# A change to a kernel

A Trainium2 kernel in raw Bass for eight cores. Each change is traced through the code before it is run; then its result is given, and at the end why.

## The inputs

From the reference program:

~~~python
kernel_name = 'mk_seq_postln_d1_jaxref_2048_a02b2d'
def setup_inputs(seed: int = 0):
    np.random.seed(seed)
    _w = jnp.asarray
    def _L0_attn_setup():
        import jax, jax.numpy as jnp
        import numpy as np
        B, S, D, H = (4, 2048, 2048, 16)
        DH = D // H
        key = jax.random.key(seed)
        ks = jax.random.split(key, 11)
        p = 0.02
        return {'x': jax.random.normal(ks[0], (B, S, D), jnp.float32), 'Wq': jax.random.normal(ks[1], (D, D), jnp.float32) * p, 'bq': jax.random.normal(ks[2], (D,), jnp.float32) * p, 'Wk': jax.random.normal(ks[3], (D, D), jnp.float32) * p, 'bk': jax.random.normal(ks[4], (D,), jnp.float32) * p, 'Wv': jax.random.normal(ks[5], (D, D), jnp.float32) * p, 'bv': jax.random.normal(ks[6], (D,), jnp.float32) * p, 'Wo': jax.random.normal(ks[7], (D, D), jnp.float32) * p, 'bo': jax.random.normal(ks[8], (D,), jnp.float32) * p, 'spiral_weight': jax.random.normal(ks[9], (H,), jnp.float32), 'helix_rotation': jax.random.normal(ks[10], (D,), jnp.float32)}
    _L0_attn_in = _L0_attn_setup()
    def _L0_ffn_setup():
        import jax, jax.numpy as jnp
        import numpy as np
        L, N, E, H, K = (2048, 8, 2048, 8192, 8)
        key = jax.random.key(seed)
        ks = jax.random.split(key, 6)
        return {'x': jax.random.normal(ks[0], (L, N, E), dtype=jnp.float32), 'proj1': jax.random.normal(ks[1], (H, E), dtype=jnp.float32) * 0.02, 'proj1_bias': jax.random.normal(ks[2], (H,), dtype=jnp.float32) * 0.02, 'proj2': jax.random.normal(ks[3], (E, H), dtype=jnp.float32) * 0.02, 'proj2_bias': jax.random.normal(ks[4], (E,), dtype=jnp.float32) * 0.02, 'gate_w': jax.random.normal(ks[5], (E, K), dtype=jnp.float32)}
    _L0_ffn_in = _L0_ffn_setup()
    _d = {
        "L0_attn_x": _L0_attn_in["x"],
        "L0_attn_Wq": _L0_attn_in["Wq"],
        "L0_attn_bq": _L0_attn_in["bq"],
        "L0_attn_Wk": _L0_attn_in["Wk"],
        "L0_attn_bk": _L0_attn_in["bk"],
        "L0_attn_Wv": _L0_attn_in["Wv"],
        "L0_attn_bv": _L0_attn_in["bv"],
        "L0_attn_Wo": _L0_attn_in["Wo"],
        "L0_attn_bo": _L0_attn_in["bo"],
        "L0_attn_spiral_weight": _L0_attn_in["spiral_weight"],
        "L0_attn_helix_rotation": _L0_attn_in["helix_rotation"],
        "L0_ffn_proj1": _L0_ffn_in["proj1"],
        "L0_ffn_proj1_bias": _L0_ffn_in["proj1_bias"],
        "L0_ffn_proj2": _L0_ffn_in["proj2"],
        "L0_ffn_proj2_bias": _L0_ffn_in["proj2_bias"],
        "L0_ffn_gate_w": _L0_ffn_in["gate_w"],
    }
    _x0 = _d["L0_attn_x"]
    _d["L0_attn_x"] = jax.random.normal(jax.random.fold_in(jax.random.key(seed), 1), (4, 2048, 2048), dtype=_x0.dtype)
    del _x0
    return _d
~~~

## The kernel

This version passes the check below. Parts that the changes do not touch are left out, as marked.

~~~python
import contextlib
import math
import numpy as np
import ml_dtypes
import concourse.bass as bass
import concourse.mybir as mybir
from concourse.bass_utils import run_bass_kernel_spmd
F32 = mybir.dt.float32
BF16 = mybir.dt.bfloat16
AF = mybir.ActivationFunctionType
ALU = mybir.AluOpType
AX = mybir.AxisListType
BF = ml_dtypes.bfloat16
PI = math.pi
RSQRT_DH = 1.0 / math.sqrt(128.0)
EPS = 1e-5
NRING = 6
G_P2 = 64
def ring(n):
    return n % NRING
def ring_full(n):
    return 16 * (n // NRING + 1)
def jobs(h):
    return 10 if h < 13 else 6 if h < 15 else 0
def per_step(h):
    return 10 if h < 13 else 8
def norm_step(h):
    return 12 if h < 13 else 13
def turn(h, tc):
    return 18 * h - (h > 0) + tc + (h > 0 and tc > 2) + (h < 15 and tc > norm_step(h))
WO_DONE = [(1, 2, 3, 4)] * 2 + [(3, 4, 1, 2)] + [(1, 2, 3, 4)] * 5
TR_BANK = [4, 6, 0, 4, 0, 4, 0, 4]
def build():
    nc = bass.Bass("TRN2", target_bir_lowering=False)
    xtc = nc.dram_tensor("xtc", [16, 128, 2048], F32, kind="ExternalInput").ap()
    xn = nc.dram_tensor("xn", [1024, 2048], F32, kind="ExternalInput").ap()
    wqt = nc.dram_tensor("wqt", [16, 128, 2048], F32, kind="ExternalInput").ap()
    wkt = nc.dram_tensor("wkt", [16, 128, 2048], F32, kind="ExternalInput").ap()
    wvc = nc.dram_tensor("wvc", [16, 128, 2048], F32, kind="ExternalInput").ap()
    won = nc.dram_tensor("won", [16, 128, 2048], F32, kind="ExternalInput").ap()
    p1t = nc.dram_tensor("p1t", [64, 128, 2048], F32, kind="ExternalInput").ap()
    p2n = nc.dram_tensor("p2n", [4, 16, 128, 2048], F32, kind="ExternalInput").ap()
    bvr = nc.dram_tensor("bvr", [1, 2048], F32, kind="ExternalInput").ap()
    bor = nc.dram_tensor("bor", [1, 2048], F32, kind="ExternalInput").ap()
    b2r = nc.dram_tensor("b2r", [1, 2048], F32, kind="ExternalInput").ap()
    b1b = nc.dram_tensor("b1b", [128, 64], F32, kind="ExternalInput").ap()
    consts = nc.dram_tensor("consts", [128, 72], F32, kind="ExternalInput").ap()
    ident = nc.dram_tensor("ident", [128, 128], BF16, kind="ExternalInput").ap()
    x1_scr = nc.dram_tensor("x1_scr", [1024, 2048], F32, kind="Internal").ap()
    r2_scr = nc.dram_tensor("r2_scr", [1024, 512], F32, kind="Internal").ap()
    out = nc.dram_tensor("out", [1024, 2048], F32, kind="ExternalOutput").ap()
    with contextlib.ExitStack() as ctx:
        def sbuf(name, shape, dt, **kw):
            return ctx.enter_context(nc.sbuf_tensor(name, shape, dt, **kw))
        def sem(name):
            return ctx.enter_context(nc.semaphore(name))
        H = sbuf("H", [128, 65536], BF16, is_transpose_dest=True)
        X = sbuf("X", [128, 16384], BF16)
        W = sbuf("W", [128, NRING * 2048], BF16)
        wslab = [W[:, i * 2048:(i + 1) * 2048] for i in range(NRING)]
        b2_bc = sbuf("b2_bc", [128, 2048], F32)
        bo_bc = sbuf("bo_bc", [128, 2048], F32)
        ident_sb = sbuf("ident_sb", [128, 128], BF16)
        ln_st = [sbuf(f"ln_st{i}", [128, 24], F32) for i in range(8)]
        ln_mv = [sbuf(f"ln_mv{i}", [128, 2], F32) for i in range(8)]
        ln_sd = [sbuf(f"ln_sd{i}", [128, 1], F32) for i in range(8)]
        ln_rs = [sbuf(f"ln_rs{i}", [128, 1], F32) for i in range(8)]
        ln_nm = [sbuf(f"ln_nm{i}", [128, 1], F32) for i in range(8)]
        eps_sb = sbuf("eps_sb", [128, 1], F32)
        pool_a = [H[:, 49152 + i * 1024:49152 + (i + 1) * 1024] for i in range(16)]
# ... lines 71 to 74 left out
        rec = X[:, 11264:13312].bitcast(F32)
        avraw = X[:, 13312:15360].bitcast(F32)
        sq_q = X[:, 15360:16384]
# ... lines 78 to 81 left out
        xb = [H[:, 16384 + i * 4096:20480 + i * 4096].bitcast(F32) for i in range(3)]
# ... lines 83 to 104 left out
        b1_sb = sbuf("b1_sb", [128, 64], F32)
        ones_sq_sb = sbuf("ones_sq_sb", [128, 128], BF16)
        onesf_sb = sbuf("onesf_sb", [128, 128], F32)
        nmax = sbuf("nmax", [128, 2], F32)
# ... lines 109 to 115 left out
        ps = ctx.enter_context(nc.psum_tensor("ps", [128, 4096], F32))
        bank = [ps[:, i * 512:(i + 1) * 512] for i in range(8)]
        pair = [ps[:, 0:1024], ps[:, 1024:2048]]
        ps_av = ps[:, 2048:3072]
        s_bias, s_late = sem("s_bias"), sem("s_late")
        s_bo = sem("s_bo")
        s_bv = [sem("s_bv0"), sem("s_bv1")]
        s_b2 = sem("s_b2")
        s_x = [sem(f"s_x{i}") for i in range(16)]
        s_wk, s_wq = sem("s_wk"), sem("s_wq")
        s_wv = [sem(f"s_wv{i}") for i in range(4)]
        s_w = [sem(f"s_w{i}") for i in range(NRING)]
        s_wo = [sem(f"s_wo{i}") for i in range(16)]
        s_wl = [sem(f"s_wl{i}") for i in range(4)]
        s_xb = [sem(f"s_xb{i}") for i in range(3)]
# ... lines 131 to 135 left out
        pe_k, pe_q, pe_v = sem("pe_k"), sem("pe_q"), sem("pe_v")
        pe_nsum, pe_nall = sem("pe_nsum"), sem("pe_nall")
        pe_sc, pe_av, pe_den = sem("pe_sc"), sem("pe_av"), sem("pe_den")
        pe_wo, pe_tr = sem("pe_wo"), sem("pe_tr")
        pe_f1, pe_p2, pe_f2 = sem("pe_f1"), sem("pe_p2"), sem("pe_f2")
        a_trig, a_k, a_q = sem("a_trig"), sem("a_k"), sem("a_q")
        a_ksq, a_qsq, a_exp = sem("a_ksq"), sem("a_qsq"), sem("a_exp")
        a_av, a_den = sem("a_av"), sem("a_den")
        a_sd1, a_x1 = sem("a_sd1"), sem("a_x1")
        a_xt, a_gelu, a_sd2 = sem("a_xt"), sem("a_gelu"), sem("a_sd2")
        a_out = sem("a_out")
        d_trig, d_const, d_v = sem("d_trig"), sem("d_const"), sem("d_v")
        d_nsel, d_nprod = sem("d_nsel"), sem("d_nprod")
        d_acc, d_hl, d_norm = sem("d_acc"), sem("d_hl"), sem("d_norm")
        d_r1 = sem("d_r1")
# ... lines 151 to 155 left out
        def x_t(c, i):
            return H[:, c * 8192 + i * 512:c * 8192 + (i + 1) * 512]
        def v_blk(c, b):
            o = 32768 + (c % 2) * 8192 + b * 512
            return H[:, o:o + 512]
        def half(i, n=1024):
            return slice(i * n, (i + 1) * n)
        block = ctx.enter_context(nc.Block())
        @block.sync
        def _(e):
            e.dma_start(out=consts_sb[:], in_=consts[:]).then_inc(s_bias, 16)
            for c in range(4):
                if c == 1:
                    e.wait_ge(d_v, 8)
                    e.dma_start(out=b1_sb[:], in_=b1b[:]).then_inc(s_late, 16)
                    e.dma_start(out=ident_sb[:], in_=ident[:]).then_inc(s_late, 16)
                    e.dma_start(out=bo_bc[:], in_=bor.to_broadcast([128, 2048]),
                                ).then_inc(s_bo, 16)
                if c >= 2:
                    e.wait_ge(d_v, 16 * (c - 1))
# ... lines 176 to 178 left out
            e.wait_ge(pe_v, 64)
            e.wait_ge(pe_q, 32)
            e.wait_ge(pe_sc, 248)
            for s in range(3):
                e.dma_start(out=xb[s], in_=xn[s * 128:(s + 1) * 128, :]).then_inc(s_xb[s], 16)
            e.wait_ge(d_v, 64)
            e.wait_ge(pe_den, 16)
            e.dma_start(out=b2_bc[:], in_=b2r.to_broadcast([128, 2048])).then_inc(s_b2, 16)
            for s in range(8):
                e.wait_ge(a_x1, s + 1)
                e.dma_start(out=x1_scr[s * 128:(s + 1) * 128, :],
                            in_=xb[s % 3]).then_inc(s_x1w[s % 3], 16)
                if s + 3 < 8:
                    e.wait_ge(s_x1w[s % 3], 16 * (s // 3 + 1))
                    e.dma_start(out=xb[s % 3],
                                in_=xn[(s + 3) * 128:(s + 4) * 128, :],
                                ).then_inc(s_xb[s % 3], 16)
            e.wait_ge(s_x1w[0], 48)
            e.wait_ge(s_x1w[1], 48)
            e.wait_ge(s_x1w[2], 32)
            def x1_load(n):
                p, s = divmod(n, 8)
                e.dma_start(out=x1ld[n % 4],
                            in_=x1_scr[s * 128:(s + 1) * 128, half(p, 512)],
                            ).then_inc(s_x1r[n % 4], 16)
# ... lines 204 to 231 left out
        def _(e):
            def load(dst, src, done):
                e.dma_start(out=dst, in_=src, max_dma_last_dim=8192).then_inc(done, 16)
            load(wslab[0], wkt[0], s_wk)
            for g in range(4):
                load(H[:, half(g, 2048)], xtc[g], s_x[g])
# ... lines 238 to 271 left out
            def slab(n, src):
                load(wslab[ring(n)], src, s_w[ring(n)])
# ... lines 274 to 296 left out
        def _(t):
            def k_mm(c, i, b):
                return t.matmul(bank[b], wslab[0][:, half(i, 128)], x_t(c, i),
                                start=(i == 0), stop=(i == 15))
            def q_mm(c, i, b):
                return t.matmul(bank[b], wslab[1][:, half(i, 128)], x_t(c, i),
                                start=(i == 0), stop=(i == 15))
            def v_mm(blk, i, b):
                return t.matmul(bank[b], x_t(blk // 4, i)[:, half(blk % 4, 128)],
                                wslab[2 + i // 4][:, half(i % 4, 512)],
                                start=(i == 0), stop=(i == 15))
            def norm_sums(h, dst):
                t.wait_ge(a_ksq, 2 * (h + 1))
                t.wait_ge(a_qsq, h + 1)
                for c in range(4):
                    t.matmul(dst[32 * c:32 * c + 32, 0:512], ones_sq_sb[:, 0:32],
                             hl[:, half(c, 512)], start=True, stop=True)
                for c in range(2):
                    ins = t.matmul(dst[64 * c:64 * c + 64, 512:1024],
                                   ones_sq_sb[:, 0:64], sq_q[:, half(c, 512)],
                                   start=True, stop=True)
                ins.then_inc(pe_nsum, 1)
            def norm_all(h, dst):
                t.wait_ge(d_nsel, h + 1)
                t.matmul(dst[:, 0:8], onesf_sb[:], nsel[:], start=True,
                         stop=True).then_inc(pe_nall, 1)
            for g in range(4):
                t.wait_ge(s_x[g], 16)
                if g == 0:
                    t.wait_ge(s_wk, 16)
# ... lines 327 to 340 left out
            for g in range(4):
# ... lines 342 to 350 left out
                for b, to in ((4, 0), (5, 2), (6, 3), (7, 1)):
# ... lines 352 to 360 left out
                    if g == 3:
                        ins.then_inc(pe_v, 1)
            def k_job(c, b):
                for i in range(16):
                    if i % 4 == 0:
                        t.wait_ge(s_x[4 * c + i // 4], 16)
                    ins = k_mm(c, i, b)
                ins.then_inc(pe_k, 1)
            def v_job(blk, b):
                for i in range(16):
                    ins = v_mm(blk, i, b)
                ins.then_inc(pe_v, 1)
            t.wait_ge(d_v, 3)
            k_job(2, 4)
            t.wait_ge(d_v, 4)
            v_job(8, 5)
            t.wait_ge(a_k, 3)
            v_job(9, 4)
            t.wait_ge(d_v, 9)
            k_job(3, 5)
            t.wait_ge(d_v, 10)
            v_job(10, 4)
            t.wait_ge(d_v, 7)
            norm_sums(0, pair[1])
            t.wait_ge(a_k, 4)
            v_job(11, 5)
            norm_all(0, pair[1])
            t.wait_ge(s_late, 32)
            def filler(h, u):
                j, i = divmod(u, 16)
                b = 6 + j % 2
                if i == 0:
                    if j < 2:
                        if h == 0:
                            t.wait_ge((a_k, a_q)[j], 2)
                        elif h <= 13:
                            t.wait_ge(d_v, 4 * h + 11 + j)
                        else:
                            t.wait_ge(a_q, 2 * h + 1 + j)
                    elif j < 6:
                        t.wait_ge(a_k, 4 * (h + 1) + j - 1)
                    elif j < 8:
                        t.wait_ge(a_q, 2 * (h + 1) + j - 5)
                    else:
                        t.wait_ge(d_v, 4 * h + j + 5)
                if u == 0:
                    t.wait_ge(s_wk, 16 * (h + 2))
                if u == 64:
                    t.wait_ge(s_wq, 16 * (h + 2))
                if j == 6 and h % 4 == 1 and i % 4 == 0:
                    t.wait_ge(s_wv[i // 4], 16 * (h // 4 + 2))
                if j < 4:
                    ins = k_mm(j, i, b)
                elif j < 6:
                    ins = q_mm(j - 4, i, b)
                else:
                    ins = v_mm((12 + 4 * h + j - 6) % 16, i, b)
                if i == 15:
                    ins.then_inc(pe_k if j < 4 else pe_q if j < 6 else pe_v, 1)
            def fill(h, u0, u1):
                for u in range(u0, min(u1, 16 * jobs(h))):
                    filler(h, u)
            def p_v(n):
                h, tc = divmod(n, 16)
                t.wait_ge(a_exp, n + 1)
                if tc == 0 and h > 0:
                    t.wait_ge(a_av, h)
                if h % 4 == 0 and tc in (0, 12, 13, 14, 15):
                    t.wait_ge(d_v, 4 * h + max(12, tc + 1))
                for sc in range(2):
                    ins = t.matmul(bank[4 + sc], v_blk(h // 4, tc)[:, half(h % 4, 128)],
                                   pbuf[n % 3][:, half(sc, 512)],
                                   start=(tc == 0), stop=(tc == 15))
                ins.then_inc(pe_av, 1)
            def denom(h, dst):
                t.wait_ge(d_hl, h + 1)
                for sc in range(2):
                    for part in range(2):
                        ins = t.matmul(dst[:, half(sc, 512)], ones_sq_sb[:],
                                       hl[:, half(2 * part + sc, 512)],
                                       start=(part == 0), stop=(part == 1))
                ins.then_inc(pe_den, 1)
            def wo_ready(d):
                t.wait_ge(s_wo[d], 16)
                t.wait_ge(d_norm, d + 1)
            def wo_mm(s, d, c):
                ins = t.matmul(bank[s * 4 + c], pool_a[d][:, half(s, 128)],
                               wo_sb[d][:, half(c, 512)], start=(d == 0), stop=(d == 15))
                if d == 15:
                    ins.then_inc(pe_wo, 1)
            for h in range(16):
                t.wait_ge(a_k, 4 * (h + 1))
                t.wait_ge(a_q, 2 * (h + 1))
                for tc in range(16):
# ... lines 455 to 476 left out
                    if tc == 2 and h > 0:
                        t.wait_ge(a_exp, n)
                        denom(h - 1, pair[(k + 1) % 2])
                    if tc == norm_step(h) and h < 15:
                        t.wait_ge(a_exp, n)
                        norm_sums(h + 1, pair[(k + 1) % 2])
                    if tc == norm_step(h) + 1 and h < 15:
# ... lines 484 to 486 left out
                    if h == 15 and tc >= 2:
# ... lines 488 to 492 left out
                    if n > 0:
                        p_v(n - 1)
                    fill(h, u + per_step(h) // 2, u + per_step(h))
            p_v(255)
            def transposes(s, b0):
                t.wait_ge(d_x1bf, s + 1)
                for k in range(2):
                    dst = bank[b0 + k].bitcast(BF16)
                    for i in range(8):
                        c = (k * 8 + i) * 128
                        ins = t.transpose(dst[:, i * 128:(i + 1) * 128],
                                          x1bf[s % 2][:, c:c + 128], ident_sb[:])
                    ins.then_inc(pe_tr, 1)
            t.wait_ge(a_av, 16)
            for d in range(8):
                for c in (0, 1):
                    wo_mm(1, d, c)
            t.wait_ge(a_exp, 255)
            denom(15, pair[(turn(15, 15) + 1) % 2])
            for d in range(8, 14):
                for c in (0, 1):
                    wo_mm(1, d, c)
            t.wait_ge(a_exp, 256)
            t.wait_ge(a_den, 16)
            for d in range(14):
                for c in range(4):
# ... lines 519 to 524 left out
            for s in range(2, 8):
                for c in ((2, 3, 0, 1) if s == 2 else range(4)):
                    b = (s % 2) * 4 + c
                    t.wait_ge(d_r1, 4 * (s - 2) + c + 1)
                    if s == 2 and c == 1:
                        t.wait_ge(d_r1, 6)
                        transposes(0, 4)
                    if s == 3 and c % 2 == 0:
                        t.wait_ge(a_xt, 2 + c)
                    if s > 3 and c == 0:
                        t.wait_ge(a_xt, 2 * (s - 1))
                    for d in range(16):
                        ins = t.matmul(bank[b], pool_a[d][:, half(s, 128)],
                                       wo_sb[d][:, half(c, 512)],
                                       start=(d == 0), stop=(d == 15))
                    ins.then_inc(pe_wo, 1)
                    if s == 2 and c == 1:
                        t.wait_ge(d_r1, 8)
                        transposes(1, 6)
                    if s > 2 and c == 1:
                        transposes(s - 1, TR_BANK[s - 1])
            def f1(ho, c, b):
                for i in range(16):
                    ins = t.matmul(bank[b], wslab[ring(ho)][:, half(i, 128)],
                                   X[:, i * 1024 + c * 512:i * 1024 + (c + 1) * 512],
                                   start=(i == 0), stop=(i == 15))
                return ins
            t.wait_ge(s_w[0], ring_full(0))
            t.wait_ge(a_xt, 14)
            f1(0, 0, 0)
            t.wait_ge(s_w[1], ring_full(1))
            f1(1, 0, 2)
            t.wait_ge(d_r1, 32)
            transposes(7, TR_BANK[7])
            t.wait_ge(a_xt, 16)
            f1(0, 1, 1).then_inc(pe_f1, 1)
            f1(1, 1, 3).then_inc(pe_f1, 1)
            for ho in range(2, 64):
                b0 = 2 * (ho % 4)
                t.wait_ge(s_w[ring(ho)], ring_full(ho))
                if ho >= 4:
                    t.wait_ge(a_gelu, ho - 3)
                for i in range(16):
                    for c in range(2):
                        ins = t.matmul(bank[b0 + c], wslab[ring(ho)][:, half(i, 128)],
                                       X[:, i * 1024 + c * 512:i * 1024 + (c + 1) * 512],
                                       start=(i == 0), stop=(i == 15))
                ins.then_inc(pe_f1, 1)
            for p in range(4):
                groups = ([[2 * i, 2 * i + 1] for i in range(8)] if p < 3 else
# ... lines 575 to 601 left out
        def _(a):
# ... lines 603 to 608 left out
            def k_out(h, c):
                a.wait_ge(pe_k, 4 * h + c + 1)
                a.activation(out=kbuf[h % 2][:, half(c, 512)], in_=k_from(h, c),
                             func=AF.Identity, scale=sinv[:, h:h + 1],
                             bias=bks[:, h:h + 1]).then_inc(a_k, 1)
            def q_out(h, c):
                a.wait_ge(pe_q, 2 * h + c + 1)
                a.activation(out=qbuf[h % 2][:, half(c, 512)], in_=q_from(h, c),
                             func=AF.Identity, scale=qsc[:, h:h + 1],
                             bias=bqs[:, h:h + 1]).then_inc(a_q, 1)
            def k_from(h, c):
                return bank[(0, 6, 4, 5)[c]] if h == 0 else bank[6 + c % 2]
            def q_from(h, c):
                return bank[(1, 7)[c]] if h == 0 else bank[6 + c % 2]
            def k_square(h, i):
                a.wait_ge(a_k, 4 * h + 2 * i + 2)
                a.activation(out=hl[:, half(i)], in_=kbuf[h % 2][:, half(i)],
                             func=AF.Square).then_inc(a_ksq, 1)
            def q_square(h):
                a.wait_ge(a_q, 2 * h + 2)
                a.activation(out=sq_q, in_=qbuf[h % 2],
                             func=AF.Square).then_inc(a_qsq, 1)
            def p_v_out(h):
                a.wait_ge(pe_av, 16 * (h + 1))
                if h > 0:
                    a.wait_ge(d_norm, h)
                a.activation(out=avraw, in_=ps_av, func=AF.Copy).then_inc(a_av, 1)
            def denom_out(h, src):
                a.wait_ge(pe_den, h + 1)
                a.activation(out=rec, in_=src, func=AF.Copy).then_inc(a_den, 1)
# ... lines 639 to 676 left out
            denom_out(15, pair[(turn(15, 15) + 1) % 2])
            def xt_copy(s):
                for k in range(2):
                    a.wait_ge(pe_tr, 2 * s + k + 1)
                    a.activation(
                        out=X[:, k * 8192:(k + 1) * 8192].rearrange(
                            "p (i c) -> p i c", c=1024)[:, :, half(s, 128)],
                        in_=bank[TR_BANK[s] + k].bitcast(BF16).rearrange(
                            "p (i c) -> p i c", c=128),
                        func=AF.Copy).then_inc(a_xt, 1)
            for s in range(8):
                if s > 2:
# ... lines 689 to 693 left out
                if s == 7:
                    xt_copy(7)
                a.activation(out=xb[s % 3], in_=xb[s % 3], func=AF.Identity,
                             scale=ln_rs[s][:], bias=ln_nm[s][:]).then_inc(a_x1, 1)
                if s == 1:
                    xt_copy(0)
                    xt_copy(1)
            a.wait_ge(s_late, 32)
            for ho in range(64):
                a.wait_ge(pe_f1, ho + 1)
                if ho == 16:
                    a.wait_ge(s_x1w[0], 48)
                    a.wait_ge(s_x1w[1], 48)
                    a.wait_ge(s_x1w[2], 32)
                a.activation(out=hid[ho], in_=ps[:, half(ho % 4)], func=AF.Gelu,
                             bias=b1_sb[:, ho:ho + 1]).then_inc(a_gelu, 1)
            for s in range(8):
                a.wait_ge(d_mv2, s + 1)
# ... lines 712 to 718 left out
        def _(v):
# ... lines 720 to 746 left out
            def v_out(m, b):
                c = m // 16
                v.wait_ge(pe_v, m + 1)
                if m % 16 == 0:
                    v.wait_ge(s_bv[c % 2], 16 * (c // 2 + 1))
                    if c >= 2:
                        v.wait_ge(pe_av, 64 * (c - 1))
                v.tensor_add(v_blk(c, m % 16), bank[b], bv_bc[c % 2]).then_inc(d_v, 1)
            def norm_pick(h, src):
                v.wait_ge(pe_nsum, h + 1)
                v.tensor_reduce(nmax[:], src.rearrange("p (n f) -> p n f", n=2), AX.X,
                                ALU.max)
                v.drain()
                v.tensor_scalar(nsel[:, 0:4], pick8_sb[:, 0:4], nmax[:, 0:1], None, ALU.mult)
                v.tensor_scalar(nsel[:, 4:8], pick8_sb[:, 4:8], nmax[:, 1:2], None,
                                ALU.mult).then_inc(d_nsel, 1)
            def norm_out(h, src):
                v.wait_ge(pe_nall, h + 1)
                v.tensor_reduce(nbc[:], src[:, 0:8].rearrange("p (n f) -> p n f", n=2),
                                AX.X, ALU.max)
                v.drain()
                if h > 0:
                    v.wait_ge(g_root, h)
                v.tensor_scalar(nprod[:], nbc[:, 0:1], nbc[:, 1:2], 1e-30, ALU.mult,
                                ALU.add).then_inc(d_nprod, 1)
            def recip(h, i):
                v.wait_ge(a_den, h + 1)
                v.reciprocal(rec[:, half(i, 256)], rec[:, half(i, 256)])
            def normalise(h):
                v.wait_ge(a_av, h + 1)
                v.drain()
                v.tensor_mul(pool_a[h], avraw, rec).then_inc(d_norm, 1)
            for m in range(11):
                v_out(m, ((2, 3, 4, 5), (0, 2, 3, 1), (5, 4, 4))[m // 4][m % 4])
            norm_pick(0, pair[1])
            v_out(11, 5)
            norm_out(0, pair[1])
            for h in range(16):
                for tc in range(16):
# ... lines 786 to 790 left out
                    if tc == 1:
                        v.wait_ge(a_exp, n + 1)
                        v.drain()
                        v.tensor_add(acc, pbuf[(n - 1) % 3], pbuf[n % 3]).then_inc(d_acc, 2)
                    if tc > 1:
                        v.wait_ge(a_exp, n + 1)
                        v.drain()
                        v.tensor_add(acc, acc, pbuf[n % 3]).then_inc(d_acc, 1)
                    if h > 0 and 3 <= tc <= 6:
                        recip(h - 1, tc - 3)
                    if h > 0 and tc == 7:
                        normalise(h - 1)
                    for j in range(6, jobs(h)):
# ... lines 804 to 810 left out
            for i in range(4):
                recip(15, i)
            normalise(15)
            def add_bo(s, c):
                if c == 0:
                    v.wait_ge(s_xb[s % 3], 16 * (s // 3 + 1))
                v.tensor_add(xb[s % 3][:, half(c, 512)], xb[s % 3][:, half(c, 512)],
                             bo_bc[:, half(c, 512)])
            v.wait_ge(s_bo, 16)
            for s in range(3):
                for c in range(4):
                    add_bo(s, c)
            v.drain()
            for s in range(8):
                for c in range(4):
                    v.wait_ge(pe_wo, 4 * s + WO_DONE[s][c])
                    v.tensor_add(xb[s % 3][:, half(c, 512)], bank[(s % 2) * 4 + c],
                                 xb[s % 3][:, half(c, 512)]).then_inc(d_r1, 1)
                    v.drain()
                    v.bn_stats(ln_st[s][:, c * 6:(c + 1) * 6], xb[s % 3][:, half(c, 512)])
                    if c == 2 and 2 <= s < 7:
                        add_bo(s + 1, 0)
                        add_bo(s + 1, 1)
# ... lines 834 to 845 left out
                if 2 <= s < 7:
                    add_bo(s + 1, 2)
                    add_bo(s + 1, 3)
                    v.drain()
            v.wait_ge(s_b2, 16)
            def add_b2(n):
                v.wait_ge(s_x1r[n % 4], 16 * (n // 4 + 1))
                v.tensor_add(x1ld[n % 4], x1ld[n % 4], b2_bc[:, half(n // 8, 512)])
# ... lines 854 to 885 left out
def stage_inputs(L0_attn_x, L0_attn_Wq, L0_attn_bq, L0_attn_Wk, L0_attn_bk,
# ... lines 887 to 892 left out
    def slabs(W, oc, ec):
        A = np.asarray(W, f).T
        return np.ascontiguousarray(
            A.reshape(ec, 128, oc, 128).transpose(2, 1, 0, 3)
        ).reshape(oc, 128, ec * 128)
    def chunks(A):
        return np.ascontiguousarray(
            A.reshape(4, 4, 128, 4, 512).transpose(3, 0, 2, 1, 4)
        ).reshape(16, 128, 2048)
# ... lines 902 to 905 left out
    def by_head(a):
        return np.asarray(a, f).reshape(16, 128).T
    consts = np.concatenate(
        [by_head(L0_attn_helix_rotation), by_head(L0_attn_bq), by_head(L0_attn_bk),
         np.tile(np.asarray(L0_attn_spiral_weight, f), (128, 1)), pick8], axis=1)
# ... lines 911 to 930 left out
        b, half = divmod(c, 2)
# ... lines 932 to 939 left out
def kernel(**inputs):
    in_maps = stage_inputs(**inputs)
    nc = build()
    res = run_bass_kernel_spmd(nc, in_maps, core_ids=list(range(8)))
    out = np.empty((4, 2048, 2048), np.float32)
    for c in range(8):
        b, half = divmod(c, 2)
        out[b, half * 1024:(half + 1) * 1024, :] = res.results[c]["out"]
    return out
~~~

## The check

Each version is built for the chip and then run in the instruction-level simulator with its race detector on. The run must end, and the outputs must be finite and agree with the reference within bounds. A version can fail by a data race, a semaphore race, a deadlock, NaN or inf, wrong values, a read of memory that it has not written, or a refusal by the build. The simulator fills memory that was never written with NaN and refuses most reads of bytes that still belong to an earlier tile.

## Change 1, to the kernel above

~~~diff
--- before.py
+++ after.py
@@ -28,8 +28,7 @@
     return 12 if h < 13 else 13
 def turn(h, tc):
     return 18 * h - (h > 0) + tc + (h > 0 and tc > 2) + (h < 15 and tc > norm_step(h))
-WO_DONE = [(1, 2, 3, 4)] * 2 + [(3, 4, 1, 2)] + [(1, 2, 3, 4)] * 5
-TR_BANK = [4, 6, 0, 4, 0, 4, 0, 4]
+TR_BANKS = [(6, 7), (0, 1), (2, 3), (6, 7), (2, 3), (6, 7), (2, 3), (1, 3)]
 def build():
     nc = bass.Bass("TRN2", target_bir_lowering=False)
     xtc = nc.dram_tensor("xtc", [16, 128, 2048], F32, kind="ExternalInput").ap()
@@ -46,6 +45,7 @@
     b1b = nc.dram_tensor("b1b", [128, 64], F32, kind="ExternalInput").ap()
     consts = nc.dram_tensor("consts", [128, 72], F32, kind="ExternalInput").ap()
     ident = nc.dram_tensor("ident", [128, 128], BF16, kind="ExternalInput").ap()
+    xbo_scr = nc.dram_tensor("xbo_scr", [1024, 2048], F32, kind="Internal").ap()
     x1_scr = nc.dram_tensor("x1_scr", [1024, 2048], F32, kind="Internal").ap()
     r2_scr = nc.dram_tensor("r2_scr", [1024, 512], F32, kind="Internal").ap()
     out = nc.dram_tensor("out", [1024, 2048], F32, kind="ExternalOutput").ap()
@@ -63,9 +63,9 @@
         ident_sb = sbuf("ident_sb", [128, 128], BF16)
         ln_st = [sbuf(f"ln_st{i}", [128, 24], F32) for i in range(8)]
         ln_mv = [sbuf(f"ln_mv{i}", [128, 2], F32) for i in range(8)]
-        ln_sd = [sbuf(f"ln_sd{i}", [128, 1], F32) for i in range(8)]
-        ln_rs = [sbuf(f"ln_rs{i}", [128, 1], F32) for i in range(8)]
-        ln_nm = [sbuf(f"ln_nm{i}", [128, 1], F32) for i in range(8)]
+        ln_cols = sbuf("ln_cols", [128, 24], F32)
+        ln_sd, ln_rs, ln_nm = [[ln_cols[:, k * 8 + i:k * 8 + i + 1] for i in range(8)]
+                               for k in range(3)]
         eps_sb = sbuf("eps_sb", [128, 1], F32)
         pool_a = [H[:, 49152 + i * 1024:49152 + (i + 1) * 1024] for i in range(16)]
         kbuf = [X[:, i * 2048:(i + 1) * 2048] for i in range(2)]
@@ -74,6 +74,8 @@
         acc = X[:, 9216:11264].bitcast(F32)
         rec = X[:, 11264:13312].bitcast(F32)
         avraw = X[:, 13312:15360].bitcast(F32)
+        rec15 = H[:, 28672:30720].bitcast(F32)
+        avraw15 = H[:, 30720:32768].bitcast(F32)
         sq_q = X[:, 15360:16384]
         hl = b2_bc[:, 0:1024].bitcast(BF16)
         bv_bc = [b2_bc[:, 1024 + i * 512:1536 + i * 512] for i in range(2)]
@@ -105,6 +107,7 @@
         b1_sb = sbuf("b1_sb", [128, 64], F32)
         ones_sq_sb = sbuf("ones_sq_sb", [128, 128], BF16)
         onesf_sb = sbuf("onesf_sb", [128, 128], F32)
+        xpiece = [sbuf(f"xpiece{i}", [128, 512], F32) for i in range(2)]
         nmax = sbuf("nmax", [128, 2], F32)
         nsel = sbuf("nsel", [128, 8], F32)
         nbc = sbuf("nbc", [128, 2], F32)
@@ -122,6 +125,9 @@
         s_bv = [sem("s_bv0"), sem("s_bv1")]
         s_b2 = sem("s_b2")
         s_x = [sem(f"s_x{i}") for i in range(16)]
+        s_xp = [sem("s_xp0"), sem("s_xp1")]
+        s_xbo = [sem("s_xbo0"), sem("s_xbo1")]
+        s_wk0 = [sem(f"s_wk0_{i}") for i in range(4)]
         s_wk, s_wq = sem("s_wk"), sem("s_wq")
         s_wv = [sem(f"s_wv{i}") for i in range(4)]
         s_w = [sem(f"s_w{i}") for i in range(NRING)]
@@ -147,7 +153,7 @@
         d_trig, d_const, d_v = sem("d_trig"), sem("d_const"), sem("d_v")
         d_nsel, d_nprod = sem("d_nsel"), sem("d_nprod")
         d_acc, d_hl, d_norm = sem("d_acc"), sem("d_hl"), sem("d_norm")
-        d_r1 = sem("d_r1")
+        d_xbo, d_r1 = sem("d_xbo"), sem("d_r1")
         d_mv1, d_x1bf = sem("d_mv1"), sem("d_x1bf")
         d_r2, d_mv2, d_nm2 = sem("d_r2"), sem("d_mv2"), sem("d_nm2")
         d_out = sem("d_out")
@@ -164,23 +170,43 @@
         @block.sync
         def _(e):
             e.dma_start(out=consts_sb[:], in_=consts[:]).then_inc(s_bias, 16)
-            for c in range(4):
-                if c == 1:
-                    e.wait_ge(d_v, 8)
-                    e.dma_start(out=b1_sb[:], in_=b1b[:]).then_inc(s_late, 16)
-                    e.dma_start(out=ident_sb[:], in_=ident[:]).then_inc(s_late, 16)
-                    e.dma_start(out=bo_bc[:], in_=bor.to_broadcast([128, 2048]),
-                                ).then_inc(s_bo, 16)
-                if c >= 2:
-                    e.wait_ge(d_v, 16 * (c - 1))
+            def load_bv(c):
                 e.dma_start(out=bv_bc[c % 2],
                             in_=bvr[:, half(c, 512)].to_broadcast([128, 512]),
                             ).then_inc(s_bv[c % 2], 16)
+            e.wait_ge(s_x[1], 16)
+            load_bv(0)
+            e.wait_ge(d_v, 12)
+            load_bv(1)
+            e.dma_start(out=b1_sb[:], in_=b1b[:]).then_inc(s_late, 16)
+            e.dma_start(out=ident_sb[:], in_=ident[:]).then_inc(s_late, 16)
+            e.dma_start(out=bo_bc[:], in_=bor.to_broadcast([128, 2048]),
+                        ).then_inc(s_bo, 16)
+            for i in range(33):
+                if i == 8:
+                    e.wait_ge(d_v, 16)
+                    load_bv(2)
+                if i == 20:
+                    e.wait_ge(d_v, 32)
+                    load_bv(3)
+                if i < 32:
+                    if i >= 2:
+                        e.wait_ge(s_xbo[i % 2], 16 * (i // 2))
+                    e.dma_start(out=xpiece[i % 2][:],
+                                in_=xn[half(i // 4, 128), half(i % 4, 512)],
+                                ).then_inc(s_xp[i % 2], 16)
+                if i > 0:
+                    e.wait_ge(d_xbo, i)
+                    e.dma_start(out=xbo_scr[half((i - 1) // 4, 128), half((i - 1) % 4, 512)],
+                                in_=xpiece[(i - 1) % 2][:]).then_inc(s_xbo[(i - 1) % 2], 16)
+            e.wait_ge(s_xbo[0], 256)
+            e.wait_ge(s_xbo[1], 256)
             e.wait_ge(pe_v, 64)
             e.wait_ge(pe_q, 32)
             e.wait_ge(pe_sc, 248)
             for s in range(3):
-                e.dma_start(out=xb[s], in_=xn[s * 128:(s + 1) * 128, :]).then_inc(s_xb[s], 16)
+                e.dma_start(out=xb[s],
+                            in_=xbo_scr[s * 128:(s + 1) * 128, :]).then_inc(s_xb[s], 16)
             e.wait_ge(d_v, 64)
             e.wait_ge(pe_den, 16)
             e.dma_start(out=b2_bc[:], in_=b2r.to_broadcast([128, 2048])).then_inc(s_b2, 16)
@@ -191,7 +217,7 @@
                 if s + 3 < 8:
                     e.wait_ge(s_x1w[s % 3], 16 * (s // 3 + 1))
                     e.dma_start(out=xb[s % 3],
-                                in_=xn[(s + 3) * 128:(s + 4) * 128, :],
+                                in_=xbo_scr[(s + 3) * 128:(s + 4) * 128, :],
                                 ).then_inc(s_xb[s % 3], 16)
             e.wait_ge(s_x1w[0], 48)
             e.wait_ge(s_x1w[1], 48)
@@ -232,8 +258,8 @@
         def _(e):
             def load(dst, src, done):
                 e.dma_start(out=dst, in_=src, max_dma_last_dim=8192).then_inc(done, 16)
-            load(wslab[0], wkt[0], s_wk)
             for g in range(4):
+                load(wslab[0][:, half(g, 512)], wkt[0][:, half(g, 512)], s_wk0[g])
                 load(H[:, half(g, 2048)], xtc[g], s_x[g])
                 load(wslab[2 + g], wvc[g], s_wv[g])
             load(wslab[1], wqt[0], s_wq)
@@ -321,9 +347,8 @@
                 t.matmul(dst[:, 0:8], onesf_sb[:], nsel[:], start=True,
                          stop=True).then_inc(pe_nall, 1)
             for g in range(4):
+                t.wait_ge(s_wk0[g], 16)
                 t.wait_ge(s_x[g], 16)
-                if g == 0:
-                    t.wait_ge(s_wk, 16)
                 for i in range(4 * g, 4 * g + 4):
                     ins = k_mm(0, i, 0)
                 if g == 3:
@@ -366,10 +391,11 @@
                         t.wait_ge(s_x[4 * c + i // 4], 16)
                     ins = k_mm(c, i, b)
                 ins.then_inc(pe_k, 1)
-            def v_job(blk, b):
-                for i in range(16):
+            def v_job(blk, b, i0=0, i1=16):
+                for i in range(i0, i1):
                     ins = v_mm(blk, i, b)
-                ins.then_inc(pe_v, 1)
+                if i1 == 16:
+                    ins.then_inc(pe_v, 1)
             t.wait_ge(d_v, 3)
             k_job(2, 4)
             t.wait_ge(d_v, 4)
@@ -377,15 +403,13 @@
             t.wait_ge(a_k, 3)
             v_job(9, 4)
             t.wait_ge(d_v, 9)
-            k_job(3, 5)
+            v_job(10, 5)
             t.wait_ge(d_v, 10)
-            v_job(10, 4)
-            t.wait_ge(d_v, 7)
+            k_job(3, 4)
+            t.wait_ge(d_v, 11)
+            v_job(11, 5, 0, 11)
             norm_sums(0, pair[1])
-            t.wait_ge(a_k, 4)
-            v_job(11, 5)
-            norm_all(0, pair[1])
-            t.wait_ge(s_late, 32)
+            v_job(11, 5, 11, 16)
             def filler(h, u):
                 j, i = divmod(u, 16)
                 b = 6 + j % 2
@@ -404,7 +428,7 @@
                     else:
                         t.wait_ge(d_v, 4 * h + j + 5)
                 if u == 0:
-                    t.wait_ge(s_wk, 16 * (h + 2))
+                    t.wait_ge(s_wk, 16 * (h + 1))
                 if u == 64:
                     t.wait_ge(s_wq, 16 * (h + 2))
                 if j == 6 and h % 4 == 1 and i % 4 == 0:
@@ -484,86 +508,103 @@
                         norm_all(h + 1, pair[(k + 1) % 2])
                     u = per_step(h) * tc
                     fill(h, u, u + per_step(h) // 2)
+                    if n == 0:
+                        norm_all(0, pair[1])
                     if h == 15 and tc >= 2:
                         if tc == 2:
                             t.wait_ge(a_q, 32)
                         wo_ready(tc - 2)
                         for c in (2, 3):
                             wo_mm(1, tc - 2, c)
+                    if n == 255:
+                        t.wait_ge(a_exp, 255)
+                        for d in range(3):
+                            for c in (0, 1):
+                                wo_mm(0, d, c)
                     if n > 0:
                         p_v(n - 1)
                     fill(h, u + per_step(h) // 2, u + per_step(h))
+            for d in range(3, 8):
+                for c in (0, 1):
+                    wo_mm(0, d, c)
             p_v(255)
-            def transposes(s, b0):
+            def transposes(s):
                 t.wait_ge(d_x1bf, s + 1)
                 for k in range(2):
-                    dst = bank[b0 + k].bitcast(BF16)
+                    dst = bank[TR_BANKS[s][k]].bitcast(BF16)
                     for i in range(8):
                         c = (k * 8 + i) * 128
                         ins = t.transpose(dst[:, i * 128:(i + 1) * 128],
                                           x1bf[s % 2][:, c:c + 128], ident_sb[:])
                     ins.then_inc(pe_tr, 1)
+            for d in range(8, 14):
+                for c in (0, 1):
+                    wo_mm(0, d, c)
             t.wait_ge(a_av, 16)
-            for d in range(8):
+            for d in range(14):
                 for c in (0, 1):
                     wo_mm(1, d, c)
-            t.wait_ge(a_exp, 255)
-            denom(15, pair[(turn(15, 15) + 1) % 2])
-            for d in range(8, 14):
-                for c in (0, 1):
-                    wo_mm(1, d, c)
-            t.wait_ge(a_exp, 256)
+                if d == 5:
+                    t.wait_ge(a_exp, 256)
+                    denom(15, pair[1])
             t.wait_ge(a_den, 16)
             for d in range(14):
-                for c in range(4):
+                for c in (2, 3):
                     wo_mm(0, d, c)
             for d in range(14, 16):
                 wo_ready(d)
                 for s in range(2):
                     for c in range(4):
                         wo_mm(s, d, c)
+            t.wait_ge(s_late, 32)
             for s in range(2, 8):
-                for c in ((2, 3, 0, 1) if s == 2 else range(4)):
-                    b = (s % 2) * 4 + c
+                for c in range(4):
                     t.wait_ge(d_r1, 4 * (s - 2) + c + 1)
-                    if s == 2 and c == 1:
-                        t.wait_ge(d_r1, 6)
-                        transposes(0, 4)
-                    if s == 3 and c % 2 == 0:
-                        t.wait_ge(a_xt, 2 + c)
-                    if s > 3 and c == 0:
+                    if s == 3 and c == 2:
+                        t.wait_ge(a_xt, 2)
+                    if s == 4 and c == 0:
+                        t.wait_ge(a_xt, 4)
+                    if s >= 4 and c == 2:
                         t.wait_ge(a_xt, 2 * (s - 1))
                     for d in range(16):
-                        ins = t.matmul(bank[b], pool_a[d][:, half(s, 128)],
+                        ins = t.matmul(bank[(s % 2) * 4 + c], pool_a[d][:, half(s, 128)],
                                        wo_sb[d][:, half(c, 512)],
                                        start=(d == 0), stop=(d == 15))
                     ins.then_inc(pe_wo, 1)
-                    if s == 2 and c == 1:
+                    if s == 2 and c == 3:
                         t.wait_ge(d_r1, 8)
-                        transposes(1, 6)
-                    if s > 2 and c == 1:
-                        transposes(s - 1, TR_BANK[s - 1])
+                        transposes(0)
+                    if s == 3 and c == 1:
+                        t.wait_ge(d_r1, 10)
+                        transposes(1)
+                    if s == 3 and c == 3:
+                        transposes(2)
+                    if s >= 4 and c == 2:
+                        transposes(s - 1)
             def f1(ho, c, b):
                 for i in range(16):
                     ins = t.matmul(bank[b], wslab[ring(ho)][:, half(i, 128)],
                                    X[:, i * 1024 + c * 512:i * 1024 + (c + 1) * 512],
                                    start=(i == 0), stop=(i == 15))
                 return ins
-            t.wait_ge(s_w[0], ring_full(0))
-            t.wait_ge(a_xt, 14)
-            f1(0, 0, 0)
-            t.wait_ge(s_w[1], ring_full(1))
-            f1(1, 0, 2)
-            t.wait_ge(d_r1, 32)
-            transposes(7, TR_BANK[7])
+            for ho in range(4):
+                t.wait_ge(s_w[ho], ring_full(ho))
+                if ho == 0:
+                    t.wait_ge(a_xt, 8)
+                if ho == 1:
+                    t.wait_ge(a_xt, 14)
+                if ho == 2:
+                    t.wait_ge(d_r1, 29)
+                if ho == 3:
+                    transposes(7)
+                f1(ho, 0, 2 * ho)
             t.wait_ge(a_xt, 16)
-            f1(0, 1, 1).then_inc(pe_f1, 1)
-            f1(1, 1, 3).then_inc(pe_f1, 1)
-            for ho in range(2, 64):
+            for ho in range(4):
+                f1(ho, 1, 2 * ho + 1).then_inc(pe_f1, 1)
+            for ho in range(4, 64):
                 b0 = 2 * (ho % 4)
                 t.wait_ge(s_w[ring(ho)], ring_full(ho))
-                if ho >= 4:
-                    t.wait_ge(a_gelu, ho - 3)
+                t.wait_ge(a_gelu, ho - 3)
                 for i in range(16):
                     for c in range(2):
                         ins = t.matmul(bank[b0 + c], wslab[ring(ho)][:, half(i, 128)],
@@ -630,12 +671,12 @@
                              func=AF.Square).then_inc(a_qsq, 1)
             def p_v_out(h):
                 a.wait_ge(pe_av, 16 * (h + 1))
-                if h > 0:
+                if 0 < h < 15:
                     a.wait_ge(d_norm, h)
-                a.activation(out=avraw, in_=ps_av, func=AF.Copy).then_inc(a_av, 1)
+                a.activation(out=avraw if h < 15 else avraw15, in_=ps_av, func=AF.Copy).then_inc(a_av, 1)
             def denom_out(h, src):
                 a.wait_ge(pe_den, h + 1)
-                a.activation(out=rec, in_=src, func=AF.Copy).then_inc(a_den, 1)
+                a.activation(out=rec if h < 15 else rec15, in_=src, func=AF.Copy).then_inc(a_den, 1)
             k_out(0, 0)
             q_out(0, 0)
             k_out(0, 1)
@@ -674,30 +715,28 @@
                         if tc == norm_step(h) - 2:
                             q_square(h + 1)
             p_v_out(15)
-            denom_out(15, pair[(turn(15, 15) + 1) % 2])
+            denom_out(15, pair[1])
             def xt_copy(s):
                 for k in range(2):
                     a.wait_ge(pe_tr, 2 * s + k + 1)
                     a.activation(
                         out=X[:, k * 8192:(k + 1) * 8192].rearrange(
                             "p (i c) -> p i c", c=1024)[:, :, half(s, 128)],
-                        in_=bank[TR_BANK[s] + k].bitcast(BF16).rearrange(
+                        in_=bank[TR_BANKS[s][k]].bitcast(BF16).rearrange(
                             "p (i c) -> p i c", c=128),
                         func=AF.Copy).then_inc(a_xt, 1)
             for s in range(8):
-                if s > 2:
+                if s > 1:
                     xt_copy(s - 1)
                 a.wait_ge(d_mv1, s + 1)
                 a.activation(out=ln_sd[s][:], in_=ln_mv[s][:, 1:2], func=AF.Sqrt,
                              bias=eps_sb[:]).then_inc(a_sd1, 1)
                 a.wait_ge(d_x1bf, s + 1)
-                if s == 7:
-                    xt_copy(7)
                 a.activation(out=xb[s % 3], in_=xb[s % 3], func=AF.Identity,
                              scale=ln_rs[s][:], bias=ln_nm[s][:]).then_inc(a_x1, 1)
                 if s == 1:
                     xt_copy(0)
-                    xt_copy(1)
+            xt_copy(7)
             a.wait_ge(s_late, 32)
             for ho in range(64):
                 a.wait_ge(pe_f1, ho + 1)
@@ -771,15 +810,21 @@
                                 ALU.add).then_inc(d_nprod, 1)
             def recip(h, i):
                 v.wait_ge(a_den, h + 1)
-                v.reciprocal(rec[:, half(i, 256)], rec[:, half(i, 256)])
+                r = rec if h < 15 else rec15
+                v.reciprocal(r[:, half(i, 256)], r[:, half(i, 256)])
             def normalise(h):
                 v.wait_ge(a_av, h + 1)
                 v.drain()
-                v.tensor_mul(pool_a[h], avraw, rec).then_inc(d_norm, 1)
-            for m in range(11):
-                v_out(m, ((2, 3, 4, 5), (0, 2, 3, 1), (5, 4, 4))[m // 4][m % 4])
-            norm_pick(0, pair[1])
-            v_out(11, 5)
+                v.tensor_mul(pool_a[h], avraw if h < 15 else avraw15,
+                             rec if h < 15 else rec15).then_inc(d_norm, 1)
+            def add_bo(i):
+                v.wait_ge(s_xp[i % 2], 16 * (i // 2 + 1))
+                v.tensor_add(xpiece[i % 2][:], xpiece[i % 2][:],
+                             bo_bc[:, half(i % 4, 512)]).then_inc(d_xbo, 1)
+            for m in range(12):
+                v_out(m, ((2, 3, 4, 5), (0, 2, 3, 1), (5, 4, 5, 5))[m // 4][m % 4])
+                if m == 10:
+                    norm_pick(0, pair[1])
             norm_out(0, pair[1])
             for h in range(16):
                 for tc in range(16):
@@ -796,10 +841,14 @@
                         v.wait_ge(a_exp, n + 1)
                         v.drain()
                         v.tensor_add(acc, acc, pbuf[n % 3]).then_inc(d_acc, 1)
-                    if h > 0 and 3 <= tc <= 6:
+                    if 0 < h < 15 and 3 <= tc <= 6:
                         recip(h - 1, tc - 3)
-                    if h > 0 and tc == 7:
+                    if 0 < h < 15 and tc == 7:
                         normalise(h - 1)
+                    if 0 < h < 12 and 8 <= tc <= 10 and 3 * h + tc < 43:
+                        if h == 1 and tc == 8:
+                            v.wait_ge(s_bo, 16)
+                        add_bo(3 * h + tc - 11)
                     for j in range(6, jobs(h)):
                         if tc == (16 * j + 15) // per_step(h):
                             v_out(6 + 4 * h + j, 6 + j % 2)
@@ -808,29 +857,18 @@
                         v.tensor_copy(hl[:, half(0)], acc)
                         v.drain()
                         v.tensor_sub(hl[:, half(1)], acc, hl[:, half(0)]).then_inc(d_hl, 1)
-            for i in range(4):
-                recip(15, i)
-            normalise(15)
-            def add_bo(s, c):
-                if c == 0:
-                    v.wait_ge(s_xb[s % 3], 16 * (s // 3 + 1))
-                v.tensor_add(xb[s % 3][:, half(c, 512)], xb[s % 3][:, half(c, 512)],
-                             bo_bc[:, half(c, 512)])
-            v.wait_ge(s_bo, 16)
-            for s in range(3):
+            for h in (14, 15):
+                for i in range(4):
+                    recip(h, i)
+                normalise(h)
+            for s in range(8):
+                v.wait_ge(s_xb[s % 3], 16 * (s // 3 + 1))
                 for c in range(4):
-                    add_bo(s, c)
-            v.drain()
-            for s in range(8):
-                for c in range(4):
-                    v.wait_ge(pe_wo, 4 * s + WO_DONE[s][c])
+                    v.wait_ge(pe_wo, 4 * s + c + 1)
                     v.tensor_add(xb[s % 3][:, half(c, 512)], bank[(s % 2) * 4 + c],
                                  xb[s % 3][:, half(c, 512)]).then_inc(d_r1, 1)
                     v.drain()
                     v.bn_stats(ln_st[s][:, c * 6:(c + 1) * 6], xb[s % 3][:, half(c, 512)])
-                    if c == 2 and 2 <= s < 7:
-                        add_bo(s + 1, 0)
-                        add_bo(s + 1, 1)
                 v.drain()
                 v.bn_aggr(ln_mv[s][:], ln_st[s][:]).then_inc(d_mv1, 1)
                 v.wait_ge(a_sd1, s + 1)
@@ -843,10 +881,6 @@
                     v.wait_ge(pe_tr, 2 * (s - 1))
                 v.tensor_scalar(x1bf[s % 2], xb[s % 3], ln_rs[s][:], ln_nm[s][:],
                                 ALU.mult, ALU.add).then_inc(d_x1bf, 1)
-                if 2 <= s < 7:
-                    add_bo(s + 1, 2)
-                    add_bo(s + 1, 3)
-                    v.drain()
             v.wait_ge(s_b2, 16)
             def add_b2(n):
                 v.wait_ge(s_x1r[n % 4], 16 * (n // 4 + 1))
~~~

### Trace

1. Hunks in order.
   - `TR_BANKS` replaces `TR_BANK` and `WO_DONE`.
   - `xbo_scr`, `ln_cols`, `rec15`, `avraw15`, `xpiece`, `s_xp`, `s_xbo`, `s_wk0` and `d_xbo` are new.
   - The sync queue delays the `bv` loads, streams 32 pieces of `xn` through `xpiece` to `xbo_scr`, and loads `xb` from `xbo_scr`.
   - The first K weight slab is split over four semaphores, so the `s_wk` target drops by 16.
   - PE prologue: v block 10 moves to bank 5, k chunk 3 moves to bank 4, v block 11 is split at 11, and `norm_all(0)` moves to n == 0.
   - PE tail: slab-0 Wo matmuls start early, `denom(15)` goes to `pair[1]`, and the transposes and first f1 groups are rearranged.
   - ACT: `avraw15`/`rec15` for head 15, and a new order of `xt_copy`.
   - DVE: v_out banks become `(5, 4, 5, 5)`, `add_bo` works per piece, and head 14's normalise moves after the loop.

2. Space. Large tensors: H 131072, X 32768, W 24576, b2_bc 8192 and bo_bc 8192 bytes per partition, 204800 in all. `xpiece` adds 4096. The printed small ones are ln_st 768, ln_mv 64, ln_cols 96, eps 4, ident 256, b1 256, ones_sq 256, onesf 512, nmax 8, nsel 32 and nbc 8, or 2260; consts adds 288. The sum is 211444 against about 212992 (208 KiB), leaving 1548. A few small tensors are in omitted lines, so the total cannot be closed, but nothing printed exceeds the limit.

3. `s_wk`. Slab 0 now signals `s_wk0[g]`, and PE waits `t.wait_ge(s_wk0[g], 16)` before i = 4g..4g+3. Those tiles read columns 128i..128i+127, and g = 1 covers 512..1023, which matches `half(g, 512)`. Later `k_job(2)` and `k_job(3)` come after all four waits on the same engine. Filler h = 0 waits `16 * (h + 1)` = 16, the first remaining increment. The counts agree.

4. The `xpiece` ring. Load i waits `s_xbo[i % 2]` at 16*(i//2): i = 2 needs 16, from the store of piece 0, which is issued at i = 1. DVE piece i waits `s_xp[i % 2]` at 16*(i//2+1); i = 31 waits 256. DVE indices are 3h+tc-11: h = 1 gives 0, 1, 2; h = 11, tc = 8 gives 30 and tc = 9 gives 31, while at tc = 10 the guard's 3h+tc is 43, which is excluded. All 32 pieces are covered. Could the sync queue stall on `d_v` 32 at i = 20? Pieces up to 19 need heads up to 7, and d_v 32 comes from v jobs in head 4 or 5. `load_bv(2)` comes at i = 8, after piece 6 was awaited in head 3 (piece 6 is h = 3). DVE block 32 needs bv(2), at head 4 or 5: v block 12+4h+j-6 at h = 5 is 32. bv(2) is issued at i = 8, after `d_xbo` 7, which is met in head 3. bv(3) at i = 20 waits `d_xbo` 19 (piece 18, head 7); block 48 is head 9. No cycle results.

5. Prologue v banks. PE: v8 in 5, v9 in 4, v10 in 5, v11 in 5. DVE: `(5, 4, 5, 5)` for m = 8..11. These match. v10 into bank 5 waits d_v 9 (v8 read), v11 into bank 5 waits d_v 11 (v10 read), and k3 into bank 4 waits d_v 10 (v9 read). PE's side and DVE's side are consistent.

6. Does the reader of k chunk 3 follow the move? PE now runs `k_job(3, 4)`, so K chunk 3 is in bank 4. The ACT side is `a.wait_ge(pe_k, 4 * h + c + 1)` with `in_=k_from(h, c)`, and `k_from` is `bank[(0, 6, 4, 5)[c]] if h == 0`. No hunk touches that line: the ACT hunk begins after it, at the tail of `q_square`. For h = 0, c = 3 ACT therefore reads bank 5 once `pe_k` reaches 4.

7. What holds bank 5 then? Right after `k_job(3, 4)` PE runs `t.wait_ge(d_v, 11)` and `v_job(11, 5, 0, 11)`, eleven matmuls into bank 5. ACT's read starts from pe_k 4, the last matmul of k3. Does a wait order the two? The only wait before v11 is on DVE's d_v 11, which says DVE has read v10. The old code had `t.wait_ge(a_k, 4)` before `v_job(11, 5)`, and that wait is removed. The next wait tied to ACT is `t.wait_ge(a_ksq, 2 * (h + 1))` in `norm_sums`, after those eleven matmuls. ACT has no wait on v11 either, since pe_v is not part of `k_out`.

8. So the ACT read of bank 5 and PE's first eleven writes there are unordered. Both touch all 128 partitions and 512 columns. DVE's `v_out(10, 5)` may also read bank 5 alongside ACT's read. The Trainium skill says that two engines on one bank and quadrant at once raise PSUM_COLLISION, reads against reads included, and that the hardware does not stall. Besides the race, kbuf[0] chunk 3 would hold v data, so K for head 0 would be wrong.

9. Does a hang come first? `norm_sums(0)` needs a_ksq 2, which needs a_k 4, which needs pe_k 4; that is already issued. `norm_pick` comes after v_out(10), before v11 is needed. `norm_all` at n = 0 needs d_nsel 1, which `norm_pick` supplies. Filler units before it wait a_k 2 and s_wk 16. No cycle.

10. Tail, briefly. turn(15, 15) = 270-1+15+1 = 285, odd, so the last scores lie in `pair[1]`. `wo_mm(0, d, 0..1)` writes banks 0 and 1 after a_exp 255, and `denom(15, pair[1])` follows a_exp 256. `p_v_out(15)` writes `avraw15`, so it need not wait for head 14's late normalise. The `rec15`/`avraw15` columns (H 28672..32767) lie past `xb[2]`, which ends at 28672; some other aliases are in omitted lines.

11. Weighing: the bank-5 clash sits in the prologue, before any output. No order exists between the read and the writes whatever the timing, so a race detector is expected to flag it. The wrong K values would also show later as a mismatch, but that comes second. The forecast is a PSUM data race on bank 5 between `k_out(0, 3)` and `v_job(11, 5, 0, 11)`.

Verdict before the run: it fails with a data race (chance of passing: 3 in 100).

### Result

The version failed with a data race.

~~~text
PsumBankConflict: PSUM bank conflict (core 0): Activation READ(ps) and the earlier PE WRITE(ps) both use PSUM bank 5, partitions 0-31, and nothing orders them: the earlier instruction is PE instruction #276 and engine Activation is only synchronized with PE instructions through #272.
Prior Instruction I-1129 :  PE Matmult out=[dt.float32@ps_set+2560:[[4096, 128], [1, 512]]] in=[dt.bfloat16@W_set+5632:[[12288, 128], [1, 512]], dt.bfloat16@H_set+18304:[[65536, 128], [1, 128]]] start_tensor_calc=False stop_tensor_calc=False tile_size=(128, 128) tile_position=(0, 0) 
Current Instruction I-10528 : ACT Activation out=[dt.bfloat16@X_set+1536:[[16384, 128], [1, 512]]] in=[dt.float32@ps_set+2560:[[4096, 128], [1, 512]], dt.float32@bks_set:[[16, 128], [1, 1]], dt.float32@sinv_set:[[16, 128], [1, 1]], 0] func=ActivationFunctionType.Identity  update:S[a_k]++1
~~~

## Trying a fix

Steps 6 and 7 found it: PE WRITE instruction #276, ps+2560, is a matmul of `v_job(11, 5, 0, 11)` in bank 5; the Activation READ is `k_out(0, 3)`, synchronized only through PE #272. `k_from` must follow `k_job(3, 4)` to bank 4.

~~~diff
--- before.py
+++ after.py
@@ -659,5 +659,5 @@
                              bias=bqs[:, h:h + 1]).then_inc(a_q, 1)
             def k_from(h, c):
-                return bank[(0, 6, 4, 5)[c]] if h == 0 else bank[6 + c % 2]
+                return bank[(0, 6, 4, 4)[c]] if h == 0 else bank[6 + c % 2]
             def q_from(h, c):
                 return bank[(1, 7)[c]] if h == 0 else bank[6 + c % 2]
~~~

ACT now reads K chunk 3 where PE wrote it. Bank 4's next writer is `p_v(0)`, after `a_exp` 1, which ACT is likely to raise only after this read; its earlier v block 9 is covered by `d_v` 10. No count or space changes. The main risk is a second fault behind unprinted score lines, where `norm_all(0)` moved to n == 0, or an unprinted alias of `rec15` and `avraw15`. The printed tail waits recount correctly. Chance of passing: 83 in 100.

The patched version passed the check.

The pass confirms that the moved fourth key chunk of head 0 is read where it was written, and that no second fault shows in the simulator; the patched version was not run on a chip. The patch cures the fault, adds no wait and gives up no part of the change. The forecast's guess about `a_exp` 1 is not needed: the printed `t.wait_ge(a_k, 4 * (h + 1))` at the head loop already precedes `p_v(0)`.

## Why change 1 failed

The rule is the Trainium skill's page on PSUM: two engines on one bank and quadrant at once collide, without a stall. Before the change, both `norm_sums(0, pair[1])`, whose wait for a_ksq 2 ACT meets only after `k_out(0, 3)`, and `t.wait_ge(a_k, 4)` stood ahead of `v_job(11, 5)`, so PE was held back until ACT had read the chunk from bank 5. With the chunk in bank 4 neither wait is needed before `v_job(11, 5, 0, 11)`, provided that `k_from` reads bank 4 too. A chip would be harmed: even without a collision, value data would enter the keys (not run).

The trace in hindsight. Steps 6 and 7 decided it, and both hold. The space total of 211444 bytes, the 32 pieces of the `xpiece` ring and turn 285 all recount. The patched version keeps the ring, the `s_wk` targets and the tail, so the doubts in steps 2 to 4, 9 and 10 are settled for the simulator, including the small tensors and aliases in left-out lines. The wrong key values of step 8 were not seen in a run, which stopped at the race; the one-line repair removes them too.

To carry over. When a change moves a matmul group to another PSUM bank, find every consumer's bank table on the other engines, and for each wait removed with the move check which read it was holding back the next writer for.
